# A change to a kernel

A Trainium2 kernel in raw Bass. Each change is traced through the code before it is run; then its result is given, and at the end why.

## The kernel

This version passes the check below. Parts that the changes do not touch are left out, as marked.

~~~python
import numpy as np
import concourse.bass as bass
from concourse import mybir
from contextlib import ExitStack
F32 = mybir.dt.float32
BF16 = mybir.dt.bfloat16
F32R = mybir.dt.float32r
F16 = mybir.dt.float16
I32 = mybir.dt.int32
U32 = mybir.dt.uint32
ALU = mybir.AluOpType
ACT = mybir.ActivationFunctionType
# ... lines 13 to 19 left out
D = 256
# ... lines 21 to 24 left out
LANES = 128
ET = -(-((EDGES + NB * (LANES - 1)) // LANES) // 4) * 4
AHEAD = 4
EXPERTS = 8
RELS = 8
# ... lines 30 to 46 left out
COLS = {"conv_bias": 3 * 3 * KD, "bn_gamma": 2 * KD, "bn_beta": 2 * KD, "moe0_ln_g": KD * (EXPERTS + 1),
# ... lines 48 to 50 left out
def col(k, name, first=0, count=1):
    at = sum(w for n, w in COLS.items() if list(COLS).index(n) < list(COLS).index(name))
    if isinstance(first, int):
        return k.col[:, at + first:at + first + count]
    return k.col[:, bass.ds(first + at, count)]
class Kernel:
    def __init__(self, nc, ins, out):
        self.nc, self.ins, self.out = nc, ins, out
# ... lines 59 to 63 left out
    def sem(self, name):
        self.layer_sems.append(self.nc.alloc_semaphore(name))
        return self.layer_sems[-1]
# ... lines 67 to 72 left out
        self.eng, self.sem, self.n = eng, sem, 0
# ... lines 74 to 77 left out
def open_slots(eng, *sems):
    for s in sems:
        eng.sem_inc(s, 1)
def tile_blocks(k, pe, i):
    word = pe.value_load(k.e_blk[0:1, bass.ds(i, 1)], min_val=0, max_val=8 ** 8 - 1)
    of = []
    for _ in range(8):
        of.append(k.nc.s_assert_within(word % 8, min_val=0, max_val=NB - 1, skip_runtime_bounds_check_because=(
            "every digit counts which of the blocks 1 to NB - 1 start at its tile or before it")))
# ... lines 87 to 92 left out
def mix_basis(k, v, basis, w, l, r, b):
    at = bass.ds(r * RELS + b, 1)
    to = w[:, :, bass.ds(r, 1), :] if not isinstance(r, int) else w[:, :, r:r + 1, :]
    base = basis[:, b:b + 1].rearrange("p o a n -> p a o n")
    if b == 0:
        return v.tensor_scalar(to, base, k.coeff[:, l, at], None, ALU.mult)
    return v.scalar_tensor_tensor(to, base, k.coeff[:, l, at], to, ALU.mult, ALU.add)
def edges(k):
    nc, P = k.nc, k.psum
    with ExitStack() as st:
# ... lines 103 to 128 left out
        rows = k.sem("edge_row_totals")
# ... lines 130 to 146 left out
        with nc.Block() as block:
# ... lines 148 to 164 left out
            def _(dve):
# ... lines 166 to 182 left out
                c(v.tensor_tensor(member[:, :, :], ge[:, 0:NB, :], ge[:, 1:NB + 1, :], ALU.subtract))
                for b in range(NB):
                    c(v.tensor_tensor_scan(count[:, b, :], ones[:, :], member[:, b, :], 0.0, ALU.mult, ALU.add))
                v.tensor_copy(tot[0:EP, 0, 0:NB], count[:, :, EC - 1]).then_inc(rows, 1)
# ... lines 187 to 266 left out
            def _(pool):
                pool.wait_ge(laned, 1)
                with pool.Fori(0, EC // 15) as i:
                    for g in range(3):
                        pool.wait_ge(lanes_used[g], i + 1)
                        nc.gpsimd.tensor_tensor(
                            hot[g][:, :, :], iota[0:EP, 0:LANES].unsqueeze(1).to_broadcast([EP, 5, LANES]),
                            lane[:, 0, bass.ds(i * 15 + g * 5, 5)].unsqueeze(2).to_broadcast([EP, 5, LANES]),
                            ALU.subtract).then_inc(lanes_far[g], 1)
                pool.wait_ge(unpacked, 1)
                with pool.Fori(0, ET // 8) as i:
                    for g in range(2):
                        pool.wait_ge(dhot_used[g], i + 1)
                        nc.gpsimd.tensor_tensor(
                            dhot[g][:, :, :], iota[:, 0:NP].unsqueeze(1).to_broadcast([LANES, 4, NP]),
                            k.e_ldst[:, bass.ds(i * 8 + g * 4, 4)].unsqueeze(2).to_broadcast([LANES, 4, NP]),
                            ALU.subtract).then_inc(dhot_far[g], 1)
# ... lines 284 to 298 left out
            def _(pe):
                t = nc.tensor
                open_slots(pe, *put_used, *lanes_used, *dhot_used, *shot_used)
                pe.wait_ge(rows, 1)
# ... lines 303 to 307 left out
                with pe.Fori(0, EC // 15) as i:
                    for n in range(15):
# ... lines 310 to 315 left out
                        if n % 5 == 4:
                            pe.wait_ge(put_used[s], i * 3 + n // 5 + 2)
                            pe.sem_inc(lanes_used[g], 1)
# ... lines 319 to 324 left out
                with pe.Fori(0, ET // 8) as i:
                    of = tile_blocks(k, pe, i * 2)
                    for n in range(8):
# ... lines 328 to 337 left out
                        if s == 3:
                            pe.wait_ge(shot_used[3], i * 2 + g + 2)
                            pe.sem_inc(dhot_used[g], 1)
# ... lines 341 to 359 left out
def normalize(k, name, x, xn, xT, rms=False, weight=None, pre=None):
    nc, P = k.nc, k.psum
    with ExitStack() as st:
# ... lines 363 to 370 left out
        with nc.Block() as block:
            @block.vector
            def _(dve):
                c, v = Chain(dve, step), nc.vector
                if pre is not None:
# ... lines 376 to 387 left out
                for b in range(NB):
# ... lines 389 to 391 left out
                    else:
                        v.tensor_scalar(xn[:, b, :], x[:, b, :], mv[:, b, 0:1], rs[:, 0, b:b + 1], ALU.subtract,
# ... lines 394 to 399 left out
            def _(act):
# ... lines 401 to 404 left out
                for m in range(KD):
                    scale = 1.0 if weight is None else weight[:, m:m + 1]
# ... lines 407 to 409 left out
def attention(k, name, qT, kT, v, vcols, oT, neg, times, meanwhile=None):
# ... lines 411 to 413 left out
    with ExitStack() as st:
# ... lines 415 to 426 left out
        with nc.Block() as block:
            @block.gpsimd
            def _(pool):
# ... lines 430 to 434 left out
                for d in range(NB):
# ... lines 436 to 440 left out
                    if meanwhile is not None:
# ... lines 442 to 444 left out
            def _(pe):
# ... lines 446 to 460 left out
                open_slots(pe, mixed[0])
# ... lines 462 to 483 left out
            def _(act):
# ... lines 485 to 489 left out
                open_slots(act, wT_ready)
# ... lines 491 to 500 left out
            def _(dve):
# ... lines 502 to 508 left out
                def add(block_, h, n):
                    s = h % 2
                    dve.wait_ge(mixed[s], n)
                    at = bass.ds(block_ * NP, NP) if not isinstance(block_, int) else \
                        slice(block_ * NP, block_ * NP + NP)
                    to = oT[s * HD:(s + 1) * HD, h // 2, at]
                    vec.tensor_tensor(to, P[s * HD:(s + 1) * HD, 6 + s, 0:NP], to, ALU.add).then_inc(taken[s], 1)
                vec.memset(wT[1][:, :, :], 0.0).then_inc(wT_cleared, 1)
                open_slots(dve, *taken)
# ... lines 518 to 540 left out
def conv_project(k, i, basis=None):
# ... lines 542 to 545 left out
    with nc.Block() as block:
# ... lines 547 to 568 left out
        def _(sp):
            sp.dma_start(k.brow[0:1, 0:D], k.ins["L0_gnn_bv"][i:i + 1]).then_inc(loaded, 16)
            if basis is not None:
# ... lines 572 to 584 left out
def batch_norm(k, i):
    nc, P = k.nc, k.psum
    name = f"bn{i}"
    with ExitStack() as st:
# ... lines 589 to 594 left out
        with nc.Block() as block:
            @block.vector
            def _(dve):
# ... lines 598 to 607 left out
                v.tensor_tensor(f[:, 3, :], col(k, "bn_beta", KD * i, KD), f[:, 3, :], ALU.subtract).then_inc(ready, 1)
# ... lines 609 to 661 left out
def add_to_x(k, name, what):
    done = k.sem(f"{name}_added")
    with k.nc.Block() as block:
        @block.vector
        def _(dve):
            k.nc.vector.tensor_tensor(k.x[:, :, :], k.x[:, :, :], what[:, :, :], ALU.add).then_inc(done, 1)
def softmax8(k, c, v, p, small, exp_to, exp_done, exp_wait):
# ... lines 669 to 671 left out
    v.tensor_tensor(p, p, wide(small[:, 0, :]), ALU.subtract).then_inc(exp_to, 1)
# ... lines 673 to 687 left out
def route(k, name, xT, tiles, router, bias, top, floor):
    nc, P = k.nc, k.psum
    with ExitStack() as st:
# ... lines 691 to 699 left out
        with nc.Block() as block:
            @block.sync
            def _(sp):
                if bias is not None:
                    sp.dma_start(brow[:, :], k.ins[bias].rearrange("(a n) -> a n", a=1)).then_inc(loaded, 16)
            @block.tensor
            def _(pe):
                t = nc.tensor
                if bias is not None:
                    pe.wait_ge(loaded, 16)
                for b in range(NB):
                    for kk in range(tiles):
                        m = t.matmul(P[0:NP, 0, b * EXPERTS:(b + 1) * EXPERTS], xT[:, kk, b * NP:(b + 1) * NP],
                                     col(k, router, kk * EXPERTS, EXPERTS), start=(kk == 0),
                                     stop=(kk == tiles - 1 and bias is None))
                    if bias is not None:
                        m = t.matmul(P[0:NP, 0, b * EXPERTS:(b + 1) * EXPERTS], k.ones[0:1, 0:NP], brow[:, :],
                                     start=False, stop=True)
                m.then_inc(logits, 1)
            @block.scalar
            def _(act):
                act.wait_ge(to_exp, 1)
                nc.scalar.activation(g[:, :, :], g[:, :, :], ACT.Exp).then_inc(exped, 1)
            @block.vector
            def _(dve):
                c, v = Chain(dve, step), nc.vector
                dve.wait_ge(logits, 1)
                c(v.tensor_copy(g[:, :, :], P[0:NP, 0, 0:NB * EXPERTS].rearrange("p (b e) -> p b e", b=NB)))
                softmax8(k, c, v, g[:, :, :], small, to_exp, exped, 1)
                rank8(k, c, v, g, rank[:, :, :], pair, tie)
                c(v.tensor_scalar(rank[:, :, :], rank[:, :, :], float(top), None, ALU.is_lt))
                c(v.tensor_tensor(g[:, :, :], g[:, :, :], rank[:, :, :], ALU.mult))
                if floor is not None:
                    c(v.tensor_reduce(small[:, 0, :], g[:, :, :], AX.X, ALU.add))
                    c(v.tensor_scalar(small[:, 0, :], small[:, 0, :], floor, None, ALU.add))
                    c(v.reciprocal(small[:, 1, :], small[:, 0, :]))
                    c(v.tensor_tensor(g[:, :, :], g[:, :, :],
                                      small[:, 1, :].unsqueeze(2).to_broadcast([NP, NB, EXPERTS]), ALU.mult))
    k.stack = k.all
def down(k, pe, hT, w, brow, tiles, rows, i, s, given, taken):
    P, t = k.psum, k.nc.tensor
    for b in range(NB):
        q = (NB * s + b) % 2
        pe.wait_ge(taken[q], i * NB + ((NB * s + b) // 2 + 1))
        for kk in range(tiles):
            m = t.matmul(P[0:NP, 6 + q, 0:D], hT[0:rows, kk, b * NP:(b + 1) * NP], w[0:rows, kk, :],
                         start=(kk == 0), stop=(brow is None and kk == tiles - 1))
        if brow is not None:
            m = t.matmul(P[0:NP, 6 + q, 0:D], k.ones[0:1, 0:NP], brow, start=False, stop=True)
        m.then_inc(given[q], 1)
def gather_outputs(k, dve, acc, i, s, given, taken):
    for b in range(NB):
        q = (NB * s + b) % 2
        dve.wait_ge(given[q], i * NB + (NB * s + b) // 2 + 1)
        k.nc.vector.scalar_tensor_tensor(acc[:, b, :], k.psum[0:NP, 6 + q, 0:D],
                                         k.gate[:, b, bass.ds(i * 2 + s, 1)], acc[:, b, :], ALU.mult,
                                         ALU.add).then_inc(taken[q], 1)
def cut(v, x, high, low, done):
    done(v.tensor_copy(high, x))
    return v.tensor_tensor(low, x, high.bitcast(F32), ALU.subtract)
def products3(t, to, w, x, start, stop):
    for n, (a, b) in enumerate(((0, 0), (1, 0), (0, 1))):
        last = t.matmul(to, w[a], x[b], start=start and n == 0, stop=stop and n == 2, skip_group_check=True)
    return last
def experts(k, name, pairs, tiles, rows, ring, w1_of, w2_of, acc, b2_of=None, b1=None, affine=None, gated=False):
    nc, P = k.nc, k.psum
# ... lines 766 to 771 stand in the diff
        raw1 = [k.sb(f"{name}_raw1_{s}", [128, NW, KD, HW]) for s in range(2)]
        raw2 = [k.sb(f"{name}_raw2_{s}", [rows, PT, D]) for s in range(2)]
        w1 = [k.sb(f"{name}_w1_{s}", [128, 2, NW, KD, rows], F32R) for s in range(ring)]
        w2 = [k.sb(f"{name}_w2_{s}", [rows, 2, D], F32R) for s in range(ring)]
        xs = 2 if affine else 1
        xe = [k.sb(f"{name}_x_{s}", [128, 2, KD, WC], F32R) for s in range(xs)]
        x = k.sb(f"{name}_x", [128, KD, NC]) if affine else k.xT
        g = [k.sb(f"{name}_g{s}", [rows, WC]) for s in range(2)]
        h = [k.sb(f"{name}_product{s}", [rows, WC]) for s in range(2)] if gated else None
        hT = [k.sb(f"{name}_hT{s}", [rows, 2, WC], F32R) for s in range(2)]
        zero = k.sb(f"{name}_zero", [1, 2 * D], F32R)
        one = k.sb(f"{name}_one", [1, NP], F32R)
        if b2_of is not None:
            b2raw = k.sb(f"{name}_b2raw", [1, 2 * D])
            b2 = k.sb(f"{name}_b2", [1, 2, 2 * D], F32R)
# ... lines 787 to 796 stand in the diff
            return P[0:NP, 4 + b // 2, (b % 2) * D:(b % 2 + 1) * D]
# ... lines 798 to 820 stand in the diff
                        e, n = i * 2 + s, 0
                        def done(ins):
# ... lines 823 to 842 stand in the diff
            @block.tensor
            def _(pe):
                t = nc.tensor
                def down(m, ready):
                    pe.wait_ge(h_ready[m % 2], ready)
                    hidden, w = hT[m % 2], w2[m % ring]
                    for b in range(NB):
                        last = products3(t, acc_of(b), [hidden[:, n, b * NP:(b + 1) * NP] for n in range(2)],
                                         [w[:, n, :] for n in range(2)], False, False)
                    if m == tiles - 1:
                        for b in range(3):
                            last = t.matmul(P[0:NP, 4 + b, :], zero[:, 0:NP], zero[:, :], start=False, stop=True)
                    last.then_inc(step_done[m % ring], 1)
                open_slots(pe, *step_done[:ring - 1])
                pe.wait_ge(cleared, 1)
                for b in range(3):
                    t.matmul(P[0:NP, 4 + b, :], zero[:, 0:NP], zero[:, :], start=True, stop=False)
                if not affine:
                    pe.wait_ge(x_ready[0], 1)
                with pe.Fori(0, pairs) as i:
                    for s in range(2):
                        if affine:
                            pe.wait_ge(x_ready[s], i + 1)
                        xp = xe[s] if affine else xe[0]
                        for m in range(tiles):
                            q, c = m % U, m % ring
                            pe.wait_ge(w_ready[c], nth(i, s, m, ring) + 1)
                            for n in range(NW):
                                pe.wait_ge(up3_taken if n else up_taken[q], nth(i, s, m, U) + 1)
                                for a in range(2):
                                    for kk in range(KD):
                                        last = products3(
                                            t, P[0:rows, 2 * (n + q) + a, 0:WC // 2],
                                            [w1[c][:, r, n, kk, :] for r in range(2)],
                                            [xp[:, r, kk, a * WC // 2:(a + 1) * WC // 2] for r in range(2)],
                                            kk == 0, kk == KD - 1)
                                last.then_inc(up3_given if n else up_given[q], 1)
                            if m == 1:
                                pe.wait_ge(output_taken, i * 2 + s + 1)
                                for b in range(3):
                                    if b2_of is None:
                                        t.matmul(P[0:NP, 4 + b, :], zero[:, 0:NP], zero[:, :], start=True, stop=False)
                                    else:
                                        for r in range(2):
                                            t.matmul(P[0:NP, 4 + b, :], one[:, :], b2[:, r, :], start=(r == 0),
                                                     stop=False)
                            down((m - 1) % tiles, nth(i, s, m + 1, 2) + 1)
                down(tiles - 1, pairs * tiles + 1)
            @block.scalar
            def _(act):
                open_slots(act, *up_taken)
                with act.Fori(0, pairs) as i:
                    for s in range(2):
                        for m in range(tiles):
                            q = m % U
                            act.wait_ge(up_given[q], nth(i, s, m, U) + 1)
                            act.wait_ge(h_ready[m % 2], nth(i, s, m, 2) + 1)
                            nc.scalar.activation(g[m % 2][:, :].rearrange("p (a n) -> p a n", a=2),
                                                 P[0:rows, 2 * q:2 * q + 2, 0:WC // 2], ACT.Silu if gated else ACT.Gelu,
                                                 bias=0.0 if gated else b1(i * 2 + s, m)).then_inc(up_taken[q], 1)
            @block.vector
            def _(dve):
                v = nc.vector
                cuts = KD if affine else 0
                def done(ins, count):
                    ins.then_inc(high_part, 1)
                    dve.wait_ge(high_part, count)
                def make_x(e, slot, kk, count):
                    done(v.tensor_scalar(x[:, kk, :], k.xT[:, kk, :], col(k, affine[0], e + kk * (EXPERTS + 1)),
# ... lines 912 to 924 stand in the diff
                v.tensor_copy(one[:, :], k.ones[0:1, 0:NP])
                for r in range(2):
                    v.tensor_copy(w2[ring - 1][:, r, :], k.zeros[0:rows, 0:D])
                    v.tensor_copy(hT[1][:, r, 0:WC // 2], k.zeros[0:rows, 0:WC // 2])
                    v.tensor_copy(hT[1][:, r, WC // 2:WC], k.zeros[0:rows, 0:WC // 2])
                    for xp in xe:
                        v.tensor_copy(xp[:, r, :, NC:WC], k.zeros[:, 0:KD * (WC - NC)].rearrange(
                            "p (a n) -> p a n", a=KD))
# ... lines 933 to 938 stand in the diff
                        last = make_x(0, 0, kk, 2 * kk + 2)
                    else:
                        last = cut(v, x[:, kk, :], xe[0][:, 0, kk, 0:NC], xe[0][:, 1, kk, 0:NC],
                                   lambda ins: done(ins, kk + 1))
                last.then_inc(x_ready[0], 1)
# ... lines 944 to 950 stand in the diff
                            dve.wait_ge(step_done[(m - 2) % ring], nth(i, s, m - 2, ring) + 2)
                            tile = g[q][:, :]
                            if gated:
                                dve.wait_ge(up3_given, nth(i, s, m, 1) + 1)
                                v.tensor_tensor(h[q][:, :].rearrange("p (a n) -> p a n", a=2), P[0:rows, 2:4, 0:WC // 2],
                                                tile.rearrange("p (a n) -> p a n", a=2), ALU.mult
                                                ).then_inc(up3_taken, 1)
                                dve.wait_ge(up3_taken, nth(i, s, m, 1) + 2)
                                tile = h[q][:, :]
                            n += 1
# ... lines 961 to 967 stand in the diff
                                ins = make_x(i * 2 + s + 1, 1 - s, (m - 3) // 2, (i * 2 + s) * per + (ahead + n))
                                if m == 5:
                                    ins.then_inc(x_ready[1 - s], 1)
                read_output(2 * pairs, lambda b: k.gate[:, b, 2 * pairs - 1:2 * pairs])
    k.stack = k.all
def moe0(k):
    normalize(k, "ln_moe0", k.x, k.xn, k.xT)
    route(k, "moe0_route", k.xT, KD, "moe0_router", "L0_ffn_br", 2, 0.0)
    normalize(k, "ln_moe0_inner", k.xn, k.xn, k.xT)
    experts(k, "moe0", EXPERTS // 2, 8, 128, 4,
            lambda sp, e, n: k.ins["L0_ffn_W1"][bass.ds(e, 1)].rearrange("o (a p) n -> p (o a) n", p=128),
            lambda sp, e: k.ins["L0_ffn_W2"][bass.ds(e, 1)].rearrange("o (a p) n -> p (o a) n", p=128),
            k.o, lambda sp, e: k.ins["L0_ffn_b2"][bass.ds(e, 1), :],
            lambda e, m: col(k, "moe0_b1", e * 8 + m), ("moe0_ln_g", "moe0_ln_b"))
    add_to_x(k, "moe0", k.o)
def sage(k):
    nc, P = k.nc, k.psum
    normalize(k, "ln_sage", k.x, k.xn, k.xT)
    with ExitStack() as st:
        k.stack = st
        w = k.sb("sage_w", [128, 2, KD, D])
        brow = k.sb("sage_b", [1, D])
        aggT = k.sb("sage_aggT", [128, KD, NC])
        rdeg = k.sb("sage_rdeg", [NP, 2, NB])
        z = k.sb("sage_z", [NP, NB, D])
        loaded, agg, agg_ready, own, neigh, step = (k.sem(f"sage_{s}") for s in (
            "loaded", "agg", "agg_copied", "own_products", "neighbour_products", "step"))
        with nc.Block() as block:
            @block.sync
            def _(sp):
                for n, m in enumerate(("W_self", "W_neigh")):
                    sp.dma_start(w[:, n], k.ins[f"L1_gnn_{m}"].rearrange("(a p) n -> p a n", p=128)
                                 ).then_inc(loaded, 16)
                sp.dma_start(brow[:, :], k.ins["L1_gnn_b"].rearrange("(a n) -> a n", a=1)).then_inc(loaded, 16)
            @block.tensor
            def _(pe):
                t = nc.tensor
                for m in range(KD):
                    for a in range(2):
                        for j in range(NB):
                            ins = t.matmul(P[:, 2 * m + a, 0:HC], k.xn[:, j, m * 128:(m + 1) * 128],
                                           k.CT[:, j, a * HC:(a + 1) * HC], start=(j == 0), stop=(j == NB - 1))
                    ins.then_inc(agg, 1)
                pe.wait_ge(loaded, 16 * 3)
                for b in range(NB):
                    q = b % 2
                    if b >= 2:
                        pe.wait_ge(step, b - 1)
                    for kk in range(KD):
                        t.matmul(P[0:NP, 4 + q, 0:D], k.xT[:, kk, b * NP:(b + 1) * NP], w[:, 0, kk, :],
                                 start=(kk == 0), stop=False)
                    t.matmul(P[0:NP, 4 + q, 0:D], k.ones[0:1, 0:NP], brow[:, :], start=False,
                             stop=True).then_inc(own, 1)
                    pe.wait_ge(agg_ready, KD)
                    for kk in range(KD):
                        ins = t.matmul(P[0:NP, 6 + q, 0:D], aggT[:, kk, b * NP:(b + 1) * NP], w[:, 1, kk, :],
                                       start=(kk == 0), stop=(kk == KD - 1))
                    ins.then_inc(neigh, 1)
# ... lines 1026 to 1045 left out
def route_graph(k):
    nc, P = k.nc, k.psum
    CAPACITY = -(-NODES * 5 // (4 * EXPERTS))
    with ExitStack() as st:
# ... lines 1050 to 1064 left out
        with nc.Block() as block:
# ... lines 1066 to 1094 left out
            def _(dve):
# ... lines 1096 to 1118 left out
                v.tensor_tensor(val[:, 2:3], val[:, 1:2], val[:, 0:1], ALU.subtract).then_inc(to_exp, 1)
# ... lines 1120 to 1125 left out
def moe1(k):
# ... lines 1127 to 1132 left out
    experts(k, "moe1", 1, hidden, 128, 4,
# ... lines 1134 to 1158 left out
def gather_tiles(k, pool, index, idx, idx_ready, idx_seen, free, rows, table, gathered):
    with pool.Fori(0, ET // 8) as i:
        for g in range(2):
# ... lines 1162 to 1164 left out
            for s in range(4):
                pool.wait_ge(free[s], i * 2 + g + 1)
                pool.sem_inc(idx_seen, 1)
                nc.gpsimd.indirect_dma_start(
                    out=rows[s][:, :], out_offset=None, in_=table,
                    in_offset=bass.IndirectOffsetOnAxis(ap=idx[g][:, s:s + 1], axis=0)).then_inc(gathered[s], 16)
def rgcn_layer(k, l, w1):
    nc, P = k.nc, k.psum
    name = f"rgcn{l}"
    with ExitStack() as st:
        k.stack = st
        w = (k.rgcn_w0, w1)[l]
# ... lines 1177 to 1180 left out
        rows = [k.sb(f"{name}_rows{s}", [LANES, D]) for s in range(4)]
# ... lines 1182 to 1189 left out
        with nc.Block() as block:
# ... lines 1191 to 1200 left out
            def _(pool):
                pool.wait_ge(stored[0], 16 * 3)
                pool.wait_ge(stored[1], 16 * 2)
                gather_tiles(k, pool, k.e_row, idx, idx_ready, idx_seen, used, rows, k.table_rows, gathered)
            @block.vector
            def _(dve):
# ... lines 1207 to 1213 left out
                def onehots(i):
                    for s in range(4):
                        at = bass.ds(i * 4 + s, 1)
                        dve.wait_ge(used[s], i + 1)
                        v.tensor_scalar(hot[s][:, :], k.const[:, C_IOTA:C_IOTA + NP], k.e_ldst[:, at],
                                        k.e_w[:, at], ALU.is_equal, ALU.mult).then_inc(hot_ready[s], 1)
                beside = 4 * RELS if l == 0 else 0
                if l == 0:
                    dve.wait_ge(k.basis_loaded, BASIS_LOADS + 16 * RELS)
                    with dve.Fori(0, RELS) as r:
                        for q in range(4):
                            onehots(r * 4 + q)
                            for b in range(2 * q, 2 * q + 2):
                                mix_basis(k, v, basis, w1, 1, r, b).then_inc(mixed, 1)
# ... lines 1228 to 1238 left out
            def _(pe):
                t = nc.tensor
                open_slots(pe, *used)
# ... lines 1242 to 1252 left out
                with pe.Fori(0, ET // 4) as i:
                    of = tile_blocks(k, pe, i)
                    for s in range(4):
# ... lines 1256 to 1258 left out
                        t.matmul(k.psum_flat[0:NP, bass.ds(b * D + 4 * 512, D)], hot[s][:, :], rows[s][:, :],
# ... lines 1260 to 1277 left out
def rgcn(k):
    normalize(k, "ln_rgcn", k.x, k.xn, k.xT)
    with ExitStack() as st:
        k.stack = st
        w1 = k.sb("rgcn_w1", [128, KD, RELS, D])
        rgcn_layer(k, 0, w1)
        turn_o(k, "rgcn_mid", k.o)
        rgcn_layer(k, 1, w1)
    k.stack = k.all
def moe2_attention(k):
# ... lines 1288 to 1290 left out
    with ExitStack() as outer:
# ... lines 1292 to 1294 left out
        with ExitStack() as st:
# ... lines 1296 to 1302 left out
            with nc.Block() as block:
# ... lines 1304 to 1311 left out
                def _(pe):
                    t = nc.tensor
                    pe.wait_ge(loaded, 16 * 6)
                    for g in range(4):
                        at = 4 * (g % 2)
                        if g >= 2:
                            pe.wait_ge(raw_taken, g - 1)
                        for n in range(2):
                            for a in range(2):
                                for kk in range(KD):
                                    m = t.matmul(P[:, at + 2 * n + a, 0:HC],
# ... lines 1323 to 1326 left out
                    pe.wait_ge(raw_taken, 4)
                    for b in range(NB):
                        for kk in range(KD):
                            m = t.matmul(P[0:NP, b, 0:D // 2], k.xT[:, kk, b * NP:(b + 1) * NP], wv[:, kk, :],
                                         start=(kk == 0), stop=(kk == KD - 1))
                    m.then_inc(vs, 1)
                @block.vector
                def _(dve):
                    c, v = Chain(dve, step), nc.vector
                    iota = k.const[0:NP, C_IOTA:C_IOTA + NC]
                    c(v.memset(k.oT[:, :, :], 0.0))
                    c(v.memset(neg[:, NB, :], 0.0))
                    for b in range(NB):
                        c(v.tensor_scalar(causal[:, b, :], iota, k.const[0:NP, C_ROW + b:C_ROW + b + 1], None,
                                          ALU.is_le))
                        c(v.tensor_scalar(neg[:, b, :], iota, k.const[0:NP, C_ROW + b:C_ROW + b + 1], NEG,
                                          ALU.is_gt, ALU.mult))
                    dve.wait_ge(loaded, 16 * 6)
                    for g in range(4):
                        dve.wait_ge(raw, g + 1)
                        at = 4 * (g % 2)
                        for n in range(2):
                            c(v.tensor_tensor(part[:, n, :].rearrange("p (a n) -> p a n", a=2),
                                              P[:, at + 2 * n:at + 2 * n + 2, 0:HC],
                                              rope[:, n, :].rearrange("p (a n) -> p a n", a=2), ALU.mult))
                        to = (k.qT if g < 2 else k.kT)[:, g % 2, 0:NC]
                        c(v.tensor_tensor(to, part[:, 0, :], part[:, 1, :], ALU.add))
                        v.tensor_scalar(to, to, 1.0, None, ALU.mult).then_inc(raw_taken, 1)
                        dve.wait_ge(raw_taken, g + 1)
                    dve.wait_ge(vs, 1)
                    v.tensor_copy(k.v[:, :, 0:D // 2], P[0:NP, 0:NB, 0:D // 2])
        attention(k, "causal", k.qT, k.kT, k.v, [0, 0, 64, 64], k.oT_padded, neg, causal)
    with ExitStack() as st:
        k.stack = st
        wo = k.sb("wo", [128, KD, D])
        loaded, out = k.sem("wo_loaded"), k.sem("wo_products")
        with nc.Block() as block:
            @block.sync
            def _(sp):
                sp.dma_start(wo[:, :, :], k.ins["moe2_wo"].rearrange("(a p) n -> p a n", p=128)).then_inc(loaded, 16)
            @block.tensor
            def _(pe):
                pe.wait_ge(loaded, 16)
                for b in range(NB):
                    for kk in range(KD):
                        m = nc.tensor.matmul(P[0:NP, b, 0:D], k.oT[:, kk, b * NP:(b + 1) * NP], wo[:, kk, :],
                                             start=(kk == 0), stop=(kk == KD - 1))
                    m.then_inc(out, 1)
            @block.vector
            def _(dve):
                for b in range(NB):
                    dve.wait_ge(out, b + 1)
                    nc.vector.tensor_tensor(k.z[:, b, :], k.xn[:, b, :], P[0:NP, b, 0:D], ALU.add)
    k.stack = k.all
HID = int(8 / 3 * D)
HT = 6
HR = -(-HID // HT)
def moe2(k):
# ... lines 1385 to 1391 stand in the diff
            k.o, gated=True)
    add_to_x(k, "moe2_z", k.z)
    add_to_x(k, "moe2", k.o)
def edge_conv(k):
    nc, P = k.nc, k.psum
    normalize(k, "ln_edge", k.x, k.xn, k.xT)
    W = 2 * D
    with ExitStack() as st:
        k.stack = st
        own = k.sb("edge_own", [NP, 2, NB, W], F32R)
        ident = k.sb("edge_ident", [128, 128], F32R)
        sums = k.sb("edge_sums", [NP, NB, W])
        with ExitStack() as st2:
            k.stack = st2
            w1 = k.sb("edge_w1", [128, 4, W])
            brow = k.sb("edge_b1", [1, W])
            other = k.sb("edge_other", [NP, NB, W])
            whole_own = k.sb("edge_whole_own", [NP, W])
            loaded, products, copied, stored, taken, step = (k.sem(f"edge_node_{s}") for s in (
                "loaded", "products", "copied", "stored", "taken", "step"))
            with nc.Block() as block:
                @block.sync
                def _(sp):
                    sp.dma_start(w1[:, :, :], k.ins["L3_gnn_W1"].rearrange("(a p) n -> p a n", p=128)
                                 ).then_inc(loaded, 16)
                    sp.dma_start(brow[:, :], k.ins["L3_gnn_b1"].rearrange("(a n) -> a n", a=1)).then_inc(loaded, 16)
                    for b in range(NB):
                        sp.wait_ge(copied, b + 1)
                        sp.dma_start(k.node_tables[b * NP:(b + 1) * NP, :], other[:, b, :]).then_inc(stored, 16)
                    sp.wait_ge(stored, 16 * NB)
                @block.tensor
                def _(pe):
                    t = nc.tensor
                    pe.wait_ge(loaded, 32)
                    for b in range(NB):
                        q = 2 * (b % 2)
                        if b >= 2:
                            pe.wait_ge(taken, b - 1)
                        for kk in range(KD):
                            t.matmul(P[0:NP, q, :], k.xT[:, kk, b * NP:(b + 1) * NP], w1[:, KD + kk, :],
                                     start=(kk == 0), stop=(kk == KD - 1))
                        for kk in range(KD):
                            t.matmul(P[0:NP, q + 1, :], k.xT[:, kk, b * NP:(b + 1) * NP], w1[:, kk, :],
                                     start=(kk == 0), stop=False)
                        t.matmul(P[0:NP, q + 1, :], k.ones[0:1, 0:NP], brow[:, :], start=False,
                                 stop=True).then_inc(products, 1)
                @block.vector
                def _(dve):
                    c, v = Chain(dve, step), nc.vector
                    v.tensor_copy(ident[:, :], k.const[:, C_ID:C_ID + 128])
                    for b in range(NB):
                        q = 2 * (b % 2)
                        dve.wait_ge(products, b + 1)
                        v.tensor_copy(other[:, b, :], P[0:NP, q, :]).then_inc(copied, 1)
                        dve.wait_ge(copied, b + 1)
                        v.tensor_tensor(whole_own[:, :], P[0:NP, q + 1, :], other[:, b, :],
                                        ALU.subtract).then_inc(taken, 1)
                        dve.wait_ge(taken, b + 1)
                        c(v.tensor_copy(own[:, 0, b, :], whole_own[:, :]))
                        c(v.tensor_tensor(own[:, 1, b, :], whole_own[:, :], own[:, 0, b, :].bitcast(F32),
                                          ALU.subtract))
        with ExitStack() as st2:
# ... lines 1454 to 1459 left out
            idx_ready, idx_seen, whole, cleared = (k.sem(f"edge_{n}") for n in (
                "idx_ready", "idx_seen", "whole", "cleared"))
            idx = [k.sb(f"edge_idx{s}", [LANES, 4], U32) for s in range(2)]
            rows = [k.sb(f"edge_rows{s}", [LANES, W]) for s in range(4)]
# ... lines 1464 to 1470 left out
            with nc.Block() as block:
                @block.gpsimd
                def _(pool):
                    gather_tiles(k, pool, k.e_srci, idx, idx_ready, idx_seen, rows_free, rows, k.node_rows, gathered)
                @block.tensor
                def _(pe):
# ... lines 1477 to 1493 left out
                    open_slots(pe, *mine, *used)
# ... lines 1495 to 1517 left out
                def _(act):
# ... lines 1519 to 1525 left out
                    open_slots(act, *high_ready)
# ... lines 1527 to 1536 left out
                def _(dve):
                    v = nc.vector
                    def onehot(i, n):
                        s, m = eights(i, n)
                        dve.wait_ge(used[s], m + 1)
                        at = slice(n, n + 1) if isinstance(i, int) else bass.ds(i * 8 + n, 1)
                        v.tensor_scalar(hot[s][:, :], k.const[:, C_IOTA:C_IOTA + NP + 1], k.e_ldst[:, at], None,
                                        ALU.is_equal).then_inc(hot_ready[s], 1)
                    def split(q, count):
                        dve.wait_ge(high_ready[q], count)
                        v.scalar_tensor_tensor(low[q][:, :], pre[q][:, :], 0.0, high[q][:, :].bitcast(F32), ALU.max,
                                               ALU.subtract).then_inc(low_ready[q], 1)
                    open_slots(dve, *rows_free)
                    v.memset(pre[3][:, :], 0.0).then_inc(cleared, 1)
                    v.tensor_copy(high[3][:, :], k.zeros[:, 0:W]).then_inc(cleared, 1)
                    dve.wait_ge(cleared, 2)
                    for n in range(3):
                        onehot(0, n)
                    with dve.Fori(0, ET // 8) as i:
                        for n in range(8):
# ... lines 1557 to 1561 left out
                            v.tensor_tensor(pre[q][:, :], P[:, 6 + n % 2, :], rows[q][:, :],
# ... lines 1563 to 1567 left out
        with ExitStack() as st2:
            k.stack = st2
            w2 = k.sb("edge_w2", [128, 4, D])
            b2 = k.sb("edge_b2", [NP, D])
# ... lines 1572 to 1576 left out
            with nc.Block() as block:
                @block.sync
                def _(sp):
                    sp.dma_start(w2[:, :, :], k.ins["L3_gnn_W2"].rearrange("(a p) n -> p a n", p=128)
                                 ).then_inc(loaded, 16)
                    sp.dma_start(b2[:, :], k.ins["edge_b2"]).then_inc(loaded, 16)
                @block.tensor
                def _(pe):
# ... lines 1585 to 1592 left out
                    for b in range(NB):
                        for kk in range(4):
                            ins = t.matmul(P[0:NP, b, 0:D], sumsT[:, kk, b * NP:(b + 1) * NP], w2[:, kk, :],
# ... lines 1596 to 1605 left out
                def _(dve):
# ... lines 1607 to 1610 left out
                    for b in range(NB):
                        dve.wait_ge(out, b + 1)
                        c(v.scalar_tensor_tensor(y[:, b, :], b2[:, :], k.deg[:, b:b + 1], P[0:NP, b, 0:D], ALU.mult,
# ... lines 1614 to 1617 left out
def moe3(k):
    nc, P = k.nc, k.psum
    tiles = 8
    normalize(k, "ln_moe3", k.x, k.xn, k.xT)
    with ExitStack() as outer:
        k.stack = outer
        hT = k.sb("moe3_hT", [128, tiles, NC])
        with ExitStack() as st:
            k.stack = st
            w1 = k.sb("moe3_w1", [128, KD, tiles * 128])
            loaded = k.sem("moe3_w1_loaded")
            given, taken = ([k.sem(f"moe3_up_{n}{s}") for s in range(2)] for n in ("given", "taken"))
            with nc.Block() as block:
                @block.sync
                def _(sp):
                    sp.dma_start(w1[:, :, :], k.ins["L3_ffn_W1"].rearrange("(a p) n -> p a n", p=128)
                                 ).then_inc(loaded, 16)
                @block.tensor
                def _(pe):
                    pe.wait_ge(loaded, 16)
                    for m in range(tiles):
# ... lines 1639 to 1641 left out
                        for a in range(2):
                            for kk in range(KD):
                                ins = nc.tensor.matmul(P[:, 2 * q + a, 0:HC], w1[:, kk, m * 128:(m + 1) * 128],
# ... lines 1645 to 1648 left out
                def _(act):
                    for m in range(tiles):
# ... lines 1651 to 1654 left out
        route(k, "moe3_route", hT, tiles, "moe3_router", "L3_ffn_bg", 1, None)
        with ExitStack() as st:
            k.stack = st
            wd = [k.sb(f"moe3_wd{s}", [128, tiles, D]) for s in range(2)]
# ... lines 1659 to 1661 left out
            cleared = k.sem("moe3_cleared")
            with nc.Block() as block:
# ... lines 1664 to 1673 left out
                def _(pe):
                    open_slots(pe, *w_used)
                    with pe.Fori(0, EXPERTS // 2) as i:
                        for s in range(2):
                            pe.wait_ge(w_loaded[s], i * 32 + 32)
                            down(k, pe, hT, wd[s], bd[s][:, :], tiles, 128, i, s, given, taken)
# ... lines 1680 to 1682 left out
                def _(dve):
                    open_slots(dve, *taken)
                    nc.vector.memset(k.o[:, :, :], 0.0).then_inc(cleared, 1)
                    dve.wait_ge(cleared, 1)
# ... lines 1687 to 1691 left out
def store(k):
    done = k.sem("stored")
    with k.nc.Block() as block:
        @block.sync
        def _(sp):
            sp.dma_start(k.out.rearrange("(b p) d -> p b d", b=NB), k.x[:, :, :]).then_inc(done, 16)
            sp.wait_ge(done, 16)
STAGES = [edges, conv_layers, moe0, sage, moe1, rgcn, moe2, edge_conv, moe3, store]
def build(nc, ins, out, stages=None):
# ... lines 1701 to 1748 left out
def layout(i):
# ... lines 1750 to 1753 left out
    def tiles(v):
# ... lines 1755 to 1761 left out
    c = {"conv_bias": tiles(np.stack([i["L0_gnn_bq"], i["L0_gnn_bk"], i["L0_gnn_bs"]], 1)),
         "bn_gamma": tiles(i["L0_gnn_bn_gamma"]), "bn_beta": tiles(i["L0_gnn_bn_beta"]),
         "moe0_ln_g": padded(i["L0_ffn_ln_g"]), "moe0_ln_b": padded(i["L0_ffn_ln_b"]),
         "moe0_b1": tiles(i["L0_ffn_b1"]), "moe3_b1": tiles(i["L3_ffn_b1"]),
         "ln1_w": tiles(i["L2_ffn_ln1_w"]), "ln2_w": tiles(i["L2_ffn_ln2_w"]),
# ... lines 1767 to 1781 left out
    wide = lambda w: np.concatenate([w, np.zeros((EXPERTS, HT * HR - HID, D), np.float32)], 1)
# ... lines 1783 to 1802 left out
    ins = {n: nc.dram_tensor(f"in_{n}", a.shape, mybir.dt.from_np(a.dtype), kind="ExternalInput").ap()
           for n, a in arrays.items()}
# ... lines 1805 to 1808 left out
~~~

## The check

Each version is built for the chip and then run in the instruction-level simulator with its race detector on. The run must end, and the outputs must be finite and agree with the reference within bounds. A version can fail by a data race, a semaphore race, a deadlock, NaN or inf, wrong values, a read of memory that it has not written, or a refusal by the build. The simulator fills memory that was never written with NaN and refuses most reads of bytes that still belong to an earlier tile. The race detector takes semaphore waits and drains, with what follows from them, as order. Queue order serves between TensorE's matmuls and transposes, except in the row-tile case below; on another engine it does not order a compute instruction's write after an earlier compute instruction's read, whatever the distance. It also counts as data races, when nothing orders them, two engines on one PSUM bank and 32-partition quadrant, reads included; two matmuls from different row tiles of one tiling mode into one bank and quadrant; and two Pool instructions in which different Q7 cores both read or both write the same 16 partitions, the cores being counted from each operand's start partition. A wait on an engine's compute instruction covers its earlier compute instructions. Most reads of SBUF or PSUM bytes last written under another tensor's name are refused, padding included.

## Change 1, to the kernel above

~~~diff
--- before.py
+++ after.py
@@ -766,6 +766,9 @@
     NW = 2 if gated else 1
     U = 1 if gated else 2
     PT = tiles // 2
+    LEAD = min(ring - 2, PT)
+    biased = 2 if b2_of is not None else 0
+    piece_loads = [16 * (NW + 1 + biased), 16 * (NW + 1)]
     HW = PT * rows
     with ExitStack() as st:
         k.stack = st
@@ -787,10 +790,11 @@
         two = lambda n: [k.sem(f"{name}_{n}{s}") for s in range(2)]
         raw_loaded, raw_used, h_ready, x_ready = (two(n) for n in ("raw_loaded", "raw_used", "h_ready", "x_ready"))
         up_given, up_taken = ([k.sem(f"{name}_{n}{s}") for s in range(U)] for n in ("up_given", "up_taken"))
-        w_ready, step_done = ([k.sem(f"{name}_{n}{s}") for s in range(ring)] for n in ("w_ready", "step_done"))
-        weight_part, high_part, activated, up3_given, up3_taken, output_taken, cleared, waited = (k.sem(f"{name}_{n}") for n in (
+        w_high, w_ready, step_done = ([k.sem(f"{name}_{n}{s}") for s in range(ring)] for n in (
+            "w_high", "w_ready", "step_done"))
+        weight_part, high_part, activated, up3_given, up3_taken, output_taken, cleared, b2_used = (k.sem(f"{name}_{n}") for n in (
             "weight_part", "high_part", "activated", "up3_given", "up3_taken", "output_taken", "cleared",
-            "waited"))
+            "b2_used"))
         def nth(i, s, m, slots):
             return (i * 2 + s) * (tiles // slots) + m // slots
         def acc_of(b):
@@ -798,23 +802,25 @@
         with nc.Block() as block:
             @block.sync
             def _(sp):
+                def load(e, p, n_before):
+                    sp.wait_ge(raw_used[p], n_before + 1)
+                    for n in range(NW):
+                        sp.dma_start(raw1[p][:, n], w1_of(sp, e, n)[:, :, p * HW:(p + 1) * HW]
+                                     ).then_inc(raw_loaded[p], 16)
+                    sp.dma_start(raw2[p][:, :, :], w2_of(sp, e)[:, p * PT:(p + 1) * PT, :]
+                                 ).then_inc(raw_loaded[p], 16)
+                    if biased and p == 0:
+                        sp.wait_ge(b2_used, n_before + 1)
+                        for n in range(2):
+                            sp.dma_start(b2raw[:, n * D:(n + 1) * D], b2_of(sp, e)).then_inc(raw_loaded[p], 16)
                 with sp.Fori(0, pairs) as i:
                     for s in range(2):
-                        e = i * 2 + s
                         for p in range(2):
-                            sp.wait_ge(raw_used[p], e + 1)
-                            for n in range(NW):
-                                sp.dma_start(raw1[p][:, n], w1_of(sp, e, n)[:, :, p * HW:(p + 1) * HW]
-                                             ).then_inc(raw_loaded[p], 16)
-                            sp.dma_start(raw2[p][:, :, :], w2_of(sp, e)[:, p * PT:(p + 1) * PT, :]
-                                         ).then_inc(raw_loaded[p], 16)
-                            if b2_of is not None and p == 0:
-                                for n in range(2):
-                                    sp.dma_start(b2raw[:, n * D:(n + 1) * D], b2_of(sp, e)).then_inc(raw_loaded[p], 16)
+                            load(i * 2 + s, p, i * 2 + s)
+                load(0, 0, 2 * pairs)
             @block.gpsimd
             def _(pool):
                 v = nc.gpsimd
-                biased = 2 if b2_of is not None else 0
                 open_slots(pool, *raw_used)
                 with pool.Fori(0, pairs) as i:
                     for s in range(2):
@@ -823,20 +829,15 @@
                             nonlocal n
                             n += 1
                             ins.then_inc(weight_part, 1)
-                            pool.wait_ge(weight_part, e * (3 * tiles + biased) + n)
-                            pool.sem_inc(waited, 1)
+                            pool.wait_ge(weight_part, e * tiles + n)
                         for m in range(tiles):
                             p, c = m // PT, m % ring
-                            pool.wait_ge(step_done[c], nth(i, s, m, ring) + 1)
-                            pool.wait_ge(raw_loaded[p], e * (16 * (NW + 1 + biased * (p == 0))) +
-                                         16 * (NW + 1 + biased * (p == 0)))
-                            pool.sem_inc(waited, 1)
-                            if m == 0 and biased:
-                                done(v.tensor_copy(b2[:, 0, :], b2raw[:, :]))
-                                done(v.tensor_tensor(b2[:, 1, :], b2raw[:, :], b2[:, 0, :].bitcast(F32), ALU.subtract))
+                            pool.wait_ge(w_high[c], nth(i, s, m, ring) + 1)
                             at = m % PT
-                            done(cut(v, raw1[p][:, :, :, at * rows:(at + 1) * rows], w1[c][:, 0], w1[c][:, 1], done))
-                            cut(v, raw2[p][:, at, :], w2[c][:, 0, :], w2[c][:, 1, :], done).then_inc(w_ready[c], 1)
+                            done(v.tensor_tensor(w1[c][:, 1], raw1[p][:, :, :, at * rows:(at + 1) * rows],
+                                                 w1[c][:, 0].bitcast(F32), ALU.subtract))
+                            v.tensor_tensor(w2[c][:, 1, :], raw2[p][:, at, :], w2[c][:, 0, :].bitcast(F32),
+                                            ALU.subtract).then_inc(w_ready[c], 1)
                             pool.wait_ge(w_ready[c], nth(i, s, m, ring) + 1)
                             if at == PT - 1:
                                 pool.sem_inc(raw_used[p], 1)
@@ -912,13 +913,18 @@
                                          col(k, affine[1], e + kk * (EXPERTS + 1)), ALU.mult, ALU.add), count - 1)
                     return cut(v, x[:, kk, :], xe[slot][:, 0, kk, 0:NC], xe[slot][:, 1, kk, 0:NC],
                                lambda ins: done(ins, count))
+                def high_weights(e, m):
+                    p, c, at = m // PT, m % ring, m % PT
+                    dve.wait_ge(raw_loaded[p], e * piece_loads[p] + piece_loads[p])
+                    v.tensor_copy(w1[c][:, 0], raw1[p][:, :, :, at * rows:(at + 1) * rows])
+                    v.tensor_copy(w2[c][:, 0, :], raw2[p][:, at, :]).then_inc(w_high[c], 1)
                 def read_output(e, column):
                     dve.wait_ge(step_done[ring - 1], e * (tiles // ring) + 1)
                     for b in range(NB):
                         last = v.scalar_tensor_tensor(acc[:, b, :], acc_of(b), column(b), acc[:, b, :], ALU.mult,
                                                       ALU.add)
                     last.then_inc(output_taken, 1)
-                open_slots(dve, h_ready[0])
+                open_slots(dve, h_ready[0], b2_used)
                 if gated:
                     open_slots(dve, up3_taken)
                 v.memset(acc[:, :, :], 0.0)
@@ -933,6 +939,8 @@
                 v.tensor_copy(zero[:, :], k.zeros[0:1, :]).then_inc(cleared, 1)
                 dve.wait_ge(cleared, 1)
                 dve.sem_inc(h_ready[1], 1)
+                for m in range(LEAD):
+                    high_weights(0, m)
                 ahead = 2 * KD if affine else KD
                 for kk in range(KD):
                     if affine:
@@ -944,7 +952,7 @@
                 with dve.Fori(0, pairs) as i:
                     for s in range(2):
                         n = 0
-                        per = tiles + 2 * cuts
+                        per = tiles + 2 * cuts + (1 if biased else 0)
                         for m in range(tiles):
                             q = m % 2
                             dve.wait_ge(up_taken[m % U], nth(i, s, m, U) + 2)
@@ -961,7 +969,13 @@
                             count = (i * 2 + s) * per + (ahead + n)
                             cut(v, tile, hT[q][:, 0, :], hT[q][:, 1, :],
                                 lambda ins: done(ins, count)).then_inc(h_ready[q], 1)
+                            far = m + LEAD
+                            high_weights(i * 2 + (s + far // tiles), far % tiles)
                             if m == 0:
+                                if biased:
+                                    n += 1
+                                    cut(v, b2raw[:, :], b2[:, 0, :], b2[:, 1, :],
+                                        lambda ins: done(ins, (i * 2 + s) * per + (ahead + n))).then_inc(b2_used, 1)
                                 read_output(i * 2 + s, lambda b: k.gate_before[:, b, bass.ds(i * 2 + s, 1)])
                             if affine and m in (3, 5):
                                 n += 2
@@ -1385,7 +1399,7 @@
     moe2_attention(k)
     normalize(k, "rms2", k.z, k.xn, k.xT, rms=True, weight=col(k, "ln2_w", 0, KD))
     route(k, "moe2_route", k.xT, KD, "moe2_router", None, 2, 1e-9)
-    experts(k, "moe2", EXPERTS // 2, HT, HR, 3,
+    experts(k, "moe2", EXPERTS // 2, HT, HR, HT,
             lambda sp, e, n: k.ins[("moe2_w1", "moe2_w3")[n]][bass.ds(e, 1)].rearrange(
                 "o (a p) n -> p (o a) n", p=128),
             lambda sp, e: k.ins["moe2_w2"][bass.ds(e, 1)].rearrange("o (a p) n -> p (o a) n", p=HR),
~~~

### Trace

1. Hunks in diff order.
- Constants: `LEAD`, `biased`, `piece_loads`.
- Semaphores: `w_high` per ring slot and `b2_used` are added; `waited` goes.
- SP: `load(e, p, n_before)`, a `b2_used` wait before the b2 DMAs, and one extra `load(0, 0, 2 * pairs)`.
- Pool: keeps only the low halves, waits `w_high[c]`, counts `weight_part` as `e * tiles + n`, and no longer cuts b2.
- DVE: `high_weights` writes `w1[c][:, 0]` and `w2[c][:, 0]`. It also opens `b2_used`, runs LEAD prologue tiles, uses a new `per`, calls with `far = m + LEAD`, and cuts b2 at m == 0.
- moe2: ring 3 becomes `HT` = 6.

2. Raw load counts. moe0 has NW=1 and biased=2, so `piece_loads` = [64, 32]. `load` issues one w1, one w2 and two b2 DMAs for p=0 (64), and two for p=1 (32). moe2 has NW=2: [48, 48], three DMAs each. DVE waits `e * piece_loads[p] + piece_loads[p]`: 64 for e=0, 128 for e=1. Can a later load fill the count early? Load e+1 of piece p needs `raw_used[p]` at e+2, which Pool gives after tile `PT - 1`. That tile follows its `w_high`, and so the DVE wait for load e. Each full total is unambiguous.

3. Raw reuse. Both DVE and Pool read raw1/raw2, but only Pool frees them. The order is DVE copies, `.then_inc(w_high[c], 1)` on the second copy (its wait covers the first), Pool's two subtractions, `pool.wait_ge(w_ready[c], ...)`, `sem_inc(raw_used[p], 1)`. So SP overwrites after both engines' reads.

4. Removed waits on Pool: `step_done[c]`, `raw_loaded[p]`, and the `waited` increments that followed them. Who protects slot c now? DVE's `step_done[(m - 2) % ring]` at `nth(i, s, m - 2, ring) + 2`, passed before `high_weights`, and Pool inherits it through `w_high`.
- Ring 4 (moe0, LEAD=2): the far slot (m+2)%4 equals (m-2)%4. For e=0, m=0: slot 2 needs -1+2=1, opened by PE. For m=1: slot 3 needs 1, which is not opened and comes from the dummy `down(7)`. That reads the zeroed `w2[3]`, so slot 3 is rewritten after that read. For m=2: slot 0 needs 2, meaning `down(0)` of this expert is complete.
- A middle trip, e=3, m=4: far=6, slot 2, wait on slot 2 at 3*2+0+2=8. One opening plus two per expert over three gives 7, and `down(2)` of e=3 gives 8. Correct.

5. Ring 6 (moe2, PT=3, LEAD=3): the far slot is (m+3)%6 while the wait is on (m+4)%6. Does the mismatch leave a race? The waited tile is m-2 and the replaced one m-3. The Trainium skill's TensorE page says MATMULs start and complete in program order, and the checker accepts TensorE queue order, so `down(m - 2)` covers `down(m - 3)` and the w1 reads ahead of it. For e=0, m=2: far=5, the zeroed slot 5; the wait is `step_done[0]` at 2, after PE's m=1, hence after the dummy down. For m=5: far=8, tile 2 of the next expert, slot 2; `step_done[3]` at e+2 covers `down(2)`. `read_output` waits `step_done[5]` at e*1+1, exactly the value after `down(5)` at m=0 of expert e.

6. Can DVE get ahead of `w_high` so that Pool mistakes the value? The next high copy into slot c needs `down` of the old tile, which needs its `w_ready`, hence Pool's pass. Only DVE increments `w_high`, once per tile. Settled.

7. Progress at start. DVE opens `h_ready[0]` and `b2_used` before its first `raw_loaded` wait; Pool opens `raw_used`. SP issues both pieces; DVE copies tiles 0 and 1 (0 to 2 in moe2); Pool makes lows; PE gets `w_ready[0]` and x. In steady state DVE trip m needs PE's up of m and `down(m - 2)`, requiring tiles up to m, whose highs date from trip m-LEAD. No cycle arises there.

8. Progress across experts. moe0 DVE at m=6 of e waits for piece 0 of e+1. SP must first issue piece 1 of e, needing Pool's tile 7 of e-1, whose high dates from m=5 of e-1. Then `raw_used[0]` at e+2 needs tile 3 of e, high from m=1. The b2 load needs `b2_used` e+2: opening plus the cuts of experts 0 to e, the last at m=0 of e. moe2 at m=3 needs Pool's tile 2 of e, high from m=5 of e-1. These close.

9. The end. For the last expert far reaches `tiles`, so e = 2*pairs. In moe0 (pairs 4) DVE waits 8*64+64=576: nine loads of 64. `load(0, 0, 8)` waits `raw_used[0]` at 9 = 1+8 and `b2_used` at 9 = 1+8. Only tiles 0..LEAD-1 are touched, all piece 0. Pool skips them, and the last `down(tiles - 1)` reads slot ring-1, which they do not write. The integer index uses `bass.ds(e, 1)`; moe1's lambdas are left out.

10. b2. DVE cuts it at m=0 of e. Is b2raw loaded? In the prologue or trip m=6 of e-1, the piece-0 wait included its two DMAs. PE reads b2 at m==1 after `output_taken` at e+1, incremented by `read_output`, later than the cut on DVE. Overwriting at e+1 follows `step_done[2]` for tile 6 of e, after PE's bias matmuls. The low half rereads `b2[:, 0, :]` after `done`.

11. `high_part` arithmetic. In moe0, m=0 uses n=1 for hT and n=2 for b2; m=3 and m=5 add 2 each; total 8+1+4=13, and `per` = 8+4+1. `ahead` 4 matches the four prologue increments. moe2: 6 per expert, ahead 2. `weight_part`: one per tile, `e * tiles + n`. Every count agrees.

12. Operands. The DVE copies have one partition dimension and at most three free dimensions, fp32 to F32R as elsewhere in `cut`. Pool subtracts SBUF operands starting at partition 0 and waits `weight_part` before its second. The high and low halves are disjoint bytes, and w_high is awaited before Pool reads the high one.

13. Space. HR=114, so three more slots cost 3*(3648+2048)=17088 bytes per partition in moe2. Its printed constants become 21888+12288+10944+6144+2048=53312 plus about 48*WC. moe0's are about 40960 plus 64*WC with x, so moe2 is near moe0's unchanged footprint for WC of several hundred. Persistent tensors and NC are not printed, so the full total cannot be formed.

14. Weighing. No race, count error or cycle appears. The riskiest access is DVE's overwrite of `w1[c][:, 0]` in ring 6, closed by `dve.wait_ge(step_done[(m - 2) % ring], nth(i, s, m - 2, ring) + 2)` with TensorE order. Residual risk is space in moe2 and moe1's unseen lambdas. The forecast is a pass.

Verdict before the run: it passes the check (chance of passing: 86 in 100).

### Result

The version passed the check.

## Why change 1 passed

A near version deadlocked:

~~~text
DeadlockException: Deadlock detected!
simulate(): machine quiescent with 7 timeline(s) still parked — deadlock:
  The program has branches, so an instruction said to be still to come may never run.
  Core 0: DVE is stuck at I-8979 (TensorCopy, kernel.py:922): moe2_raw_loaded1 (Sem146) is 384 and must be >= 432. Everything found on this core that adds to it has run; SP I-7853 (DMACopy, kernel.py:810) is the last in program order.
  Core 0: ACT is stuck at I-8995 (EventSemaphore): barrier_Pool_Activation_PE_DVE_SP_release (Sem97) is 0 and must be >= 1. PL I-9004 (EventSemaphore) would add 4, but comes 1 instruction after I-9003, where PL is stuck; 16 more instructions would add to it.
[cut]
~~~

From that version to this one (the hunks that bear on the fault; 6 others are left out):

~~~diff
--- before.py
+++ after.py
@@ -767,5 +767,5 @@
     U = 1 if gated else 2
     PT = tiles // 2
-    LEAD = ring - 2
+    LEAD = min(ring - 2, PT)
     biased = 2 if b2_of is not None else 0
     piece_loads = [16 * (NW + 1 + biased), 16 * (NW + 1)]
~~~

The easiest place to break is the end of the DVE loop. `high_weights` runs LEAD tiles ahead, so in the last expert it asks for tiles of an expert after the last. SP serves that with one extra call, `load(0, 0, 2 * pairs)`, which is piece 0 only. The look-ahead must therefore stay within PT tiles, and `LEAD = min(ring - 2, PT)` keeps it there. In moe2 (ring 6, PT 3) LEAD is 3, so the last trip m=5 has far=8, tile 2, piece 0. In moe0 LEAD is 2 against PT 4.

The near version had `LEAD = ring - 2`, which is 4 in moe2. Its last trip has far=9, tile 3, piece 1, with e=8. The wait `dve.wait_ge(raw_loaded[p], e * piece_loads[p] + piece_loads[p])` asks for 8*48+48=432, while eight piece-1 loads of 48 give 384. The message prints exactly these for `moe2_raw_loaded1`, with DVE at TensorCopy I-8979, and says everything found that adds to it has run. The rule comes from the code and the message: a wait needs increments that some engine issues. The six hunks left out are not printed here, but the `LEAD` line and the printed `piece_loads` line give both numbers of the message; b2 does not enter this count, since moe2 passes no b2.

On a chip. No chip run of this version is shown, and a pass in the simulator leaves that open.

The trace in hindsight. The forecast was right. Step 9 decided it: the look-ahead past the last expert touches "Only tiles 0..LEAD-1 are touched, all piece 0", matched by the extra load. It recounts for moe0 (576, nine loads of 64) and holds for moe2, where tiles 0 to 2 need 432 on piece 0. Step 9 did not quote the `min(ring - 2, PT)` line that makes this true. Step 5's slot mismatch in ring 6 and the counts in step 11 (13 and 6) also recount.

Steps 9 and 13 left doubts resting on left-out lines: moe1's lambdas and the full space total. The result settles both for this build and simulator run.

To carry over. When a consumer is made to run ahead of its loop over loaded pieces, compute the last trip's furthest tile, find its piece, and check that the loader's extra issue after the loop covers that piece's semaphore total for every caller's ring and tile count.
